# A change to a kernel

A Trainium2 kernel in raw Bass. Each change is traced through the code before it is run; then its result is given, and at the end why.

## The inputs

From the reference program:

~~~python
kernel_name = 'mk_lm_tower_d4_tok_ids512_r4_46eee4'
~~~

The reference program's inputs, by name, type and shape:

~~~text
x: int32 [2, 1024]
L0_tok_feature_table: float32 [121, 37]
L0_tok_special_embed: float32 [4, 128]
L0_tok_W1: float32 [37, 64]
L0_tok_b1: float32 [64]
L0_tok_W2: float32 [64, 128]
L0_tok_b2: float32 [128]
L0_attn_Wq: float32 [128, 128]
L0_attn_bq: float32 [128]
L0_attn_Wk: float32 [128, 128]
L0_attn_bk: float32 [128]
L0_attn_Wv: float32 [128, 128]
L0_attn_bv: float32 [128]
L0_ffn_fc1_w: float32 [512, 128]
L0_ffn_fc1_b: float32 [512]
L0_ffn_fc2_w: float32 [64, 512]
L0_ffn_fc2_b: float32 [64]
L1_attn_w_attn: float32 [128, 1544]
L1_attn_w_proj: float32 [512, 128]
L1_ffn_ln_g: float32 [128]
L1_ffn_ln_b: float32 [128]
L1_ffn_w_r: float32 [8, 128]
L1_ffn_b_r: float32 [8]
L1_ffn_W1: float32 [8, 128, 512]
L1_ffn_b1: float32 [8, 512]
L1_ffn_W2: float32 [8, 512, 128]
L1_ffn_b2: float32 [8, 128]
L2_attn_w_qkv: float32 [384, 128]
L2_attn_w_proj: float32 [128, 128]
L2_attn_b_proj: float32 [128]
L2_ffn_pos_w: float32 [128, 1, 3]
L2_ffn_pos_b: float32 [128]
L2_ffn_qkv_w: float32 [384, 128]
L2_ffn_qkv_b: float32 [384]
L2_ffn_wo_w: float32 [128, 128]
L2_ffn_wo_b: float32 [128]
L3_attn_Lambda_re: float32 [64]
L3_attn_Lambda_im: float32 [64]
L3_attn_B: float32 [64, 128, 2]
L3_attn_C: float32 [128, 64, 2]
L3_attn_D: float32 [128]
L3_attn_log_step: float32 [64]
L3_ffn_gate_w: float32 [128, 16]
L3_ffn_gate_b: float32 [16]
L3_ffn_shared_w1: float32 [128, 192]
L3_ffn_shared_b1: float32 [192]
L3_ffn_shared_w2: float32 [96, 128]
L3_ffn_shared_b2: float32 [128]
L3_ffn_shared_act: float32 [5]
L3_ffn_expert_w1: float32 [16, 128, 192]
L3_ffn_expert_b1: float32 [16, 192]
L3_ffn_expert_w2: float32 [16, 96, 128]
L3_ffn_expert_b2: float32 [16, 128]
L3_ffn_expert_act: float32 [16, 5]
~~~

## The kernel

This version passes the check below. Parts that the changes do not touch are left out, as marked.

~~~python
from contextlib import ExitStack
import numpy as np
import concourse.bass as bass
from concourse import mybir
F32 = mybir.dt.float32
I32 = mybir.dt.int32
ACT = mybir.ActivationFunctionType
ALU = mybir.AluOpType
AX = mybir.AxisListType
P = 128
D = 128
B = 2
S = 1024
N = B * S
TILES = N // P
CH = S // P
BF16 = mybir.dt.bfloat16
VOC = 121
EPS = 1e-5
BANK = 512
# ... lines 21 to 38 left out
CONST_COLS = {"ident": 128, "interp": 128, "pairmean": 128, "one": 128, "pid": 1, "quarter": 4, "order": 16,
              "expand": 256, "ropecos": S, "ropesin": S}
FIRST_CONSTS = sum(CONST_COLS.values()) - 2 * S
def constants():
    out = {}
    out["ident"] = np.eye(P, dtype=np.float32)
    half, pos = D // 2, np.linspace(0.0, 1.0, D, dtype=np.float32) * np.float32(D // 2 - 1)
    i0 = np.clip(np.floor(pos).astype(np.int32), 0, half - 2)
    w = pos - i0.astype(np.float32)
    up = np.zeros((D, half), np.float32)
    up[np.arange(D), i0] += 1.0 - w
    up[np.arange(D), i0 + 1] += w
    out["interp"] = np.repeat(up, 2, axis=1) * np.float32(0.5)
# ... lines 52 to 54 left out
    div = np.float32(2.0 * np.pi) / np.power(np.float32(S), np.arange(0, RET_D, 2, dtype=np.float32) / np.float32(RET_D))
    ang = np.arange(S, dtype=np.float32)[:, None] * div[None, :].astype(np.float32)
# ... lines 57 to 65 left out
QUADS = 4
SCORE_UNITS = 10
SCORES = [("near", 0, 0), ("near", 1, 0), ("mid", 1, 0), ("near", 2, 0), ("far", 2, 0), ("far", 2, 1),
          ("near", 3, 0), ("mid", 3, 0), ("far", 3, 0), ("far", 3, 1)]
def layernorm(nc, m, name, src, dst, dstT, gain=None, shift=None):
    with ExitStack() as ctx:
# ... lines 72 to 78 left out
        halves = [slice(k * HALF, (k + 1) * HALF) for k in range(2)]
# ... lines 80 to 117 left out
        def _(act):
            for g in range(TILES // 4):
# ... lines 120 to 123 left out
                else:
                    act.activation(out, ps[:, g, :], ACT.Identity, bias=shift, scale=gain)
# ... lines 126 to 188 left out
def stage_l0_tables(nc, m, w):
    with ExitStack() as ctx:
# ... lines 191 to 198 left out
        count, absent, diag = sb("count", [VOC, B]), sb("absent", [VOC, B]), sb("diag", [VOC, B, VOC])
# ... lines 200 to 213 left out
        SC = float(D) ** -0.5
# ... lines 215 to 245 left out
        def _(act):
# ... lines 247 to 251 left out
            act.activation(hid[:, :], ps_e[0:64, 0:VOC], ACT.Relu, bias=m.tok_b1[:, 0:1]).then_inc(act_step, 1)
# ... lines 253 to 257 left out
            act.activation(qT[:, :], ps_q[:, 0:VOC], ACT.Identity, bias=m.bq[:, 0:1]).then_inc(act_step, 1)
            act.wait_ge(pe_step, 7)
            act.activation(kT[:, :], ps_k[:, 0:VOC], ACT.Identity, bias=m.bk[:, 0:1]).then_inc(act_step, 1)
            act.wait_ge(dve_step, 14)
            for b in range(B):
                act.activation(prob[:, b, :], ps_s[0:VOC, b * VOC:(b + 1) * VOC], ACT.Exp, bias=nmx[:, b:b + 1],
                               scale=SC).then_inc(act_step, 1)
# ... lines 265 to 287 left out
        def _(dve):
# ... lines 289 to 309 left out
            link(dve.tensor_reduce(count[:, :], m.onehot[:, :].rearrange("p (b n) -> p b n", b=B), AX.X, ALU.add))
            link(dve.tensor_scalar(absent[:, :], count[:, :], 0.0, -BIG, ALU.is_equal, ALU.mult))
# ... lines 312 to 320 left out
            for b in range(B):
                ins = dve.tensor_scalar(vw[:, b, :], v[:, :], count[:, b:b + 1], None, ALU.mult)
# ... lines 323 to 333 left out
def stage_l0_ffn(nc, m, w):
    NP = N // 2
    with ExitStack() as ctx:
# ... lines 337 to 385 left out
        def _(act):
# ... lines 387 to 389 left out
            for i in range(8):
                b, c = i // 4, i % 4
                act.wait_ge(hid_ready, i + 1)
                act.activation(hid[:, c, b * BANK:(b + 1) * BANK], ps_h[:, i % 2, :], ACT.Gelu,
                               bias=m.fc1_b[:, c:c + 1]).then_inc(hid_done, 1)
# ... lines 395 to 423 left out
def l1_gates(nc, m, r):
    with ExitStack() as ctx:
# ... lines 426 to 473 left out
            pool.tensor_copy(r.pick[:, :, :], rows[:, :].unsqueeze(2).broadcast_to([P, RET_H, P])).then_inc(picked, 1)
            pool.tensor_copy(r.pickquad[:, :, :].rearrange("p q (h x) -> p (q h) x", x=32),
                             rows[:, :].unsqueeze(2).broadcast_to([P, RET_H, 32])).then_inc(picked, 1)
        @block.scalar
        def _(act):
            act.wait_ge(dve_step, 2)
            act.activation(u[:, :], w1[:, :], ACT.Exp, scale=-1.0).then_inc(act_step, 1)
            act.wait_ge(dve_step, 3)
            act.activation(lw[:, :], w1[:, :], ACT.Ln).then_inc(act_step, 1)
            for t in range(TILES):
                act.wait_ge(v_ready, t + 1)
                act.activation(r.v[:, t, :, 0:RET_D], ps_v[:, t % 2, :].rearrange("p (h d) -> p h d", h=RET_H), ACT.Copy)\
                   .then_inc(v_done, 1)
                if t == TILES - 5:
                    act.wait_ge(split_step, 2)
                    act.activation(r.Lsplit[32:64, :], rest[32:64, :], ACT.Copy)
        @block.vector
        def _(dve):
            steps = [0]
            def link(ins):
                steps[0] += 1
                ins.then_inc(dve_step, 1)
                dve.wait_ge(dve_step, steps[0])
            dve.wait_ge(gates_ready, 1)
            link(dve.tensor_scalar(x[:, :], ps_l[:, 1, 0:TILES * RET_H], GATE_BIAS, None, ALU.add))
            link(dve.scalar_tensor_tensor(w1[:, :], x[:, :], -1.0, x[:, :], ALU.mult, ALU.max))
            dve.wait_ge(act_step, 1)
            link(dve.tensor_scalar(w1[:, :], u[:, :], 1.0, None, ALU.add))
            dve.wait_ge(act_step, 2)
            link(dve.tensor_scalar(w1[:, :], w1[:, :], -1.0, 1e-30, ALU.add, ALU.max))
            link(dve.reciprocal(w1[:, :], w1[:, :]))
            link(dve.tensor_tensor(lw[:, :], lw[:, :], u[:, :], ALU.mult))
            link(dve.tensor_tensor(lw[:, :], lw[:, :], w1[:, :], ALU.mult))
            link(dve.scalar_tensor_tensor(x[:, :], x[:, :], 0.0, lw[:, :], ALU.min, ALU.subtract))
            dve.wait_ge(v_ones, 2)
            link(dve.tensor_copy(spread[:, :, :].rearrange("p t (k z) -> p t k z", k=3)[:, :, :, 0:RET_H],
                                 x[:, :].rearrange("p (t h) -> p t h", h=RET_H).unsqueeze(2).broadcast_to([P, TILES, 3, RET_H])))
            dve.wait_ge(gates_ready, 2)
            for b in range(B):
                lg = ps_g[0:SPLIT, 2 * b:2 * b + 2, :].rearrange("p g n -> p (g n)")
                to = LT[:, b * S:(b + 1) * S]
                ins = dve.tensor_tensor_scan(to, lg, to, 0.0, ALU.add, ALU.add)
            link(ins)
            dve.wait_ge(v_ones, 3)
            dve.tensor_copy(r.Lsplit[0:SPLIT, :], LT[:, :]).then_inc(split_step, 1)
            dve.wait_ge(split_step, 1)
            dve.tensor_tensor(rest[:, :], LT[:, :], r.Lsplit[0:SPLIT, :], ALU.subtract).then_inc(split_step, 1)
            dve.wait_ge(pe_step, 1)
            link(dve.tensor_copy(r.Lcol[:, :, :].rearrange("p t h -> p (t h)"), ps_l[:, 0, 0:TILES * RET_H]))
            dve.wait_ge(split_step, 2)
            dve.tensor_copy(r.Lsplit[64:SPLIT, :], rest[64:SPLIT, :]).then_inc(split_step, 1)
            dve.wait_ge(split_step, 3)
            dve.tensor_tensor(rest[64:SPLIT, :], rest[64:SPLIT, :], r.Lsplit[64:SPLIT, :], ALU.subtract).then_inc(split_step, 1)
            dve.wait_ge(split_step, 4)
            dve.tensor_copy(r.Lsplit[64:SPLIT, :], rest[64:SPLIT, :])
def l1_heads(nc, m, r):
    FAR, MID, NEAR = 0, 1, 2
    RING = 3
    with ExitStack() as ctx:
        def sb(name, shape, dt=F32):
            return ctx.enter_context(nc.sbuf_tensor(f"l1h_{name}", shape, dt))
        sem = signals(nc, m, "l1h_")
        qk = sb("qk", [P, 2, 2, S])
        faded = sb("faded", [P, 3, 2, S])
        fade = sb("fade", [P, 3, S])
        down, up = sb("down", [P, CH - 1]), sb("up", [P, CH - 1])
        turn = sb("turn", [P, 2, 2, BANK])
        score = sb("score", [P, RING, 4, BANK])
        decay = sb("decay", [P, 2, 4, 2 * P])
        rden = sb("rden", [P, 4, 2])
        yn = m.xn[:, :, :].rearrange("p t d -> p (t d)")[:, 0:2 * 512].rearrange("p (a e n) -> p a e n", a=2, e=2)
        yT = sb("yT", [P, 2, BANK])
        work = ctx.enter_context(nc.psum_tensor("l1h_work", [P, 4, BANK], F32))
        yps = ctx.enter_context(nc.psum_tensor("l1h_y", [P, 2, BANK], F32))
        aux = ctx.enter_context(nc.psum_tensor("l1h_aux", [P, 2, BANK], F32))
        turn_filled, turn_used, turn_step, turned = (sem(x) for x in ("turn_filled", "turn_used", "turn_step", "turned"))
        fade_filled, refs_read, fade_ready, faded_ready = (sem(x) for x in ("fade_filled", "refs_read", "fade_ready", "faded_ready"))
        gap_filled, gap_done, exp_done, decay_ready = (sem(x) for x in ("gap_filled", "gap_done", "exp_done", "decay_ready"))
        qk_filled, squared, masked, av_done = (sem(x) for x in ("qk_filled", "squared", "masked", "av_done"))
        den_step, normed, y_flipped, yT_ready, out_filled, added = (
# ... lines 554 to 601 stand in the diff
                return [(2 * c, 0, 0, "raw"), (2 * c + 1, 1, P, "raw"), (2 * c, 1, 2 * P, NEAR)]
            first = 2 * (c - 1) if kind == "mid" else 2 * p
            level = MID if kind == "mid" else FAR
            return [(first + a, e, a * 2 * P + e * P, level) for a in range(2) for e in range(2)]
        @block.tensor
        def _(pe):
            aux_at = [0]
            def aux_bank():
                k = aux_at[0]
                aux_at[0] += 1
                if k >= 2:
                    pe.wait_ge(*freed(*aux_jobs[k - 2]))
                return aux[:, k % 2, :]
            def turn_(n, k):
                half, kind, part = k // 4, 1 - (k // 2) % 2, k % 2
                b, quad = n // 2, n % 2
# ... lines 618 to 625 stand in the diff
                b, quad, c, pair = n // 2, n % 2, k // 2, k % 2
                bank = aux_bank()
                for x in range(2):
                    ins = pe.matmul(bank[:, x * 256:(x + 1) * 256], r.pick[:, 4 * quad + 2 * pair + x, :],
                                    r.Lsplit[:, b * S + c * 256:b * S + (c + 1) * 256], start=True, stop=True)
                ins.then_inc(gap_filled, 1)
            def flip(n, c):
                pe.wait_ge(normed, 4 * n + c + 1)
                bank = aux_bank()
                for z in range(2):
                    for e in range(2):
                        ins = pe.transpose(bank[:, z * 256 + e * P:z * 256 + (e + 1) * P], yn[:, c % 2, e, z * P:(z + 1) * P], m.ident)
                ins.then_inc(y_flipped, 1)
            def out(n, c):
                pe.wait_ge(yT_ready, 4 * n + c + 1)
                bank = aux_bank()
                for e in range(2):
                    for z in range(2):
                        ins = pe.matmul(bank[:, e * P:(e + 1) * P], yT[:, c % 2, z * 256 + e * P:z * 256 + (e + 1) * P],
                                        m.w_proj1[:, 2 * (n % 2) + z, :], start=(z == 0), stop=(z == 1))
                ins.then_inc(out_filled, 1)
            def scores(n, u):
                kind, c, p = SCORES[u]
                half = c // 2
                if kind == "near":
                    pe.wait_ge(turned, 8 * n + 4 * half + 4)
                    pe.wait_ge(faded_ready, 6 * n + 2 * half + 1)
                elif kind == "mid":
                    pe.wait_ge(faded_ready, 6 * n + 2 * half + 2)
                else:
                    pe.wait_ge(faded_ready, 6 * n + 6)
                if 10 * n + u >= 1:
                    pe.wait_ge(squared, 10 * n + u)
                if kind == "near":
                    regions = [(j, slice((2 * c + e) * P, (2 * c + e + 1) * P), at, level) for j, e, at, level in key_block(kind, c, p)]
                else:
                    regions = [(j, slice(2 * c * P, (2 * c + 2) * P), at, level) for j, e, at, level in key_block(kind, c, p) if e == 0]
                for j, t, at, level in regions:
                    for part in range(2):
                        for head in range(4):
                            lanes = slice(32 * head, 32 * head + 32)
                            k = qk[lanes, 1, part, j * P:(j + 1) * P] if level == "raw" else faded[lanes, level, part, j * P:(j + 1) * P]
                            q = qk[lanes, 0, part, t] if level == "raw" else faded[lanes, level, part, t]
                            ins = pe.matmul(work[:, head, at:at + t.stop - t.start], k, q, start=(part == 0), stop=(part == 1))
                ins.then_inc(qk_filled, 1)
            def values(n, u):
                kind, c, p = SCORES[u]
                b, quad, job = n // 2, n % 2, 10 * n + u
                if kind == "near":
                    pe.wait_ge(masked, 4 * n + c + 1)
                    if 4 * n + c >= 1:
                        pe.wait_ge(normed, 4 * n + c)
                pe.wait_ge(squared, job + 1)
                last = u == SCORE_UNITS - 1 or SCORES[u + 1][1] != c
                blocks = key_block(kind, c, p)
                for head in range(4):
                    for i, (j, e, at, level) in enumerate(blocks):
                        to = (head % 2) * 130 + e * 65
                        ins = pe.matmul(yps[:, head // 2, to:to + 65], score[:, job % RING, head, at:at + P], r.v[:, b * CH + j, 4 * quad + head, :],
                                        start=(kind == "near" and head % 2 == 0 and i == 0),
                                        stop=(last and head % 2 == 1 and i == len(blocks) - 1), skip_group_check=True)
                ins.then_inc(av_done, 1)
            pe.wait_ge(m.s_wproj1, 16)
            work_of = {"turn": turn_, "fade": fade_, "gap": gap, "flip": flip, "out": out, "scores": scores, "values": values}
            for kind, n, k in order():
                if kind in work_of:
                    work_of[kind](n, k)
        @block.vector
        def _(dve):
            aux_at = [0]
            def turn_(n, k, bank):
                half, kind, part = k // 4, 1 - (k // 2) % 2, k % 2
                t = slice(half * BANK, (half + 1) * BANK)
                dve.wait_ge(turn_filled, 8 * n + k + 1)
                if k % 2 == 0 and 8 * n + k >= 2:
                    dve.wait_ge(turned, 8 * n + k)
                dve.tensor_tensor(turn[:, part, 0, :], bank, m.ropecos[:, t], ALU.mult)
                dve.tensor_tensor(turn[:, part, 1, :], bank, m.ropesin[:, t], ALU.mult).then_inc(turn_used, 1)
                if part == 1:
                    dve.wait_ge(turn_used, 8 * n + k + 1)
                    if n >= 1:
                        dve.wait_ge(qk_filled, 10 * (n - 1) + (2 if half == 0 else 7))
# ... lines 708 to 720 stand in the diff
                b, quad, c, pair = n // 2, n % 2, k // 2, k % 2
                dve.wait_ge(gap_filled, 8 * n + k + 1)
                if 4 * n + c >= 2:
                    dve.wait_ge(masked, 4 * n + c - 1)
                for x in range(2):
                    head = 2 * pair + x
                    ins = dve.tensor_tensor(decay[:, c % 2, head, :].rearrange("p (e t) -> p e t", e=2),
                                            bank[:, x * 256:(x + 1) * 256].rearrange("p (e t) -> p e t", e=2),
                                            r.Lcol[:, b * CH + 2 * c:b * CH + 2 * c + 2, 4 * quad + head].unsqueeze(2)
                                            .broadcast_to([P, 2, P]), ALU.subtract)
                ins.then_inc(gap_done, 1)
            def mask(n, c):
                u = [i for i, s in enumerate(SCORES) if s[0] == "near" and s[1] == c][0]
                dve.wait_ge(squared, 10 * n + u + 1)
                dve.wait_ge(decay_ready, 4 * n + c + 1)
                s = score[:, (10 * n + u) % RING, :, 0:2 * P]
                dve.tensor_tensor(s, s, decay[:, c % 2, :, :], ALU.mult).then_inc(masked, 1)
            def norm(n, c):
                u = max(i for i, s in enumerate(SCORES) if s[1] == c)
                dve.wait_ge(av_done, 10 * n + u + 1)
                if 4 * n + c >= 2:
                    dve.wait_ge(y_flipped, 4 * n + c - 1)
                y = yps[:, :, 0:260].rearrange("p a (x e d) -> p a x e d", x=2, e=2)
                rd = rden[:, :, :].rearrange("p (a x) e -> p a x e", a=2)
                dve.tensor_scalar(rd, y[:, :, :, :, RET_D], 1e-6, None, ALU.max).then_inc(den_step, 1)
                dve.wait_ge(den_step, 2 * (4 * n + c) + 1)
                dve.reciprocal(rd, rd).then_inc(den_step, 1)
                dve.wait_ge(den_step, 2 * (4 * n + c) + 2)
                for e in range(2):
                    ins = dve.tensor_tensor(yn[:, c % 2, e, :].rearrange("p (a x d) -> p a x d", a=2, x=2), y[:, :, :, e, 0:RET_D],
                                            rd[:, :, :, e].unsqueeze(3).broadcast_to([P, 2, 2, RET_D]), ALU.mult)
                ins.then_inc(normed, 1)
            def out(n, c, bank):
                dve.wait_ge(out_filled, 4 * n + c + 1)
                if 4 * n + c >= 1:
                    dve.wait_ge(added, 4 * n + c)
                hh = m.h[:, (n // 2) * CH + 2 * c:(n // 2) * CH + 2 * c + 2, :]
                dve.tensor_tensor(hh, hh, bank[:, 0:256].rearrange("p (e d) -> p e d", e=2), ALU.add).then_inc(added, 1)
            dve.wait_ge(m.s_consts, 16)
            on_aux = {"turn": turn_, "fade": fade_, "gap": gap, "out": out}
            for kind, n, k in order():
                if kind in ("turn", "fade", "gap", "flip", "out"):
                    if kind in on_aux:
                        on_aux[kind](n, k, aux[:, aux_at[0] % 2, :])
                    aux_at[0] += 1
                elif kind == "mask":
                    mask(n, k)
                elif kind == "norm":
                    norm(n, k)
        @block.scalar
        def _(act):
            aux_at = [0]
            def scores(n, u):
                job = 10 * n + u
                act.wait_ge(qk_filled, job + 1)
                if job >= RING:
# ... lines 777 to 802 stand in the diff
                act.activation(d, d, ACT.Exp).then_inc(exp_done, 1)
            def flip(n, c, bank):
                act.wait_ge(y_flipped, 4 * n + c + 1)
                if 4 * n + c >= 2:
                    act.wait_ge(out_filled, 4 * n + c - 1)
                act.activation(yT[:, c % 2, :], bank, ACT.Copy).then_inc(yT_ready, 1)
            on_aux = {"fade": fade_, "flip": flip}
            for kind, n, k in order():
                if kind in ("turn", "fade", "gap", "flip", "out"):
                    if kind in on_aux:
                        on_aux[kind](n, k, aux[:, aux_at[0] % 2, :])
                    aux_at[0] += 1
                elif kind == "scores":
                    scores(n, k)
                elif kind == "decay":
                    decay_(n, k)
        @block.gpsimd
        def _(pool):
            def decay_(n, c):
                pool.wait_ge(exp_done, 4 * n + c + 1)
                g = decay[:, c % 2, :, :].rearrange("p h (e t) -> p (h e) t", e=2)
                pool.affine_select(out=g, in_=g, compare_op=ALU.is_ge, fill=0.0, base=0, pattern=[[0, 8], [1, P]],
                                   channel_multiplier=-1).then_inc(decay_ready, 1)
            def copy(n, group):
# ... lines 827 to 833 stand in the diff
                for kind in ((1, 0) if level != FAR else (1 - half,)):
                    for part in range(2):
                        if level == FAR:
                            t = slice(half * BANK, (half + 1) * BANK)
                            x, f, y = qk[:, kind, part, t], fade[:, FAR, t], faded[:, FAR, part, t]
                        else:
                            def lanes(a):
                                return a[:, half * BANK:(half + 1) * BANK].rearrange("p (g two c) -> p two g c", two=2, c=span)[:, 1 - kind]
                            x, f, y = lanes(qk[:, kind, part, :]), lanes(fade[:, level, :]), lanes(faded[:, level, part, :])
                        ins = pool.tensor_tensor(y, x, f, ALU.mult)
                ins.then_inc(faded_ready, 1)
            for kind, n, k in order():
                if kind == "decay":
                    decay_(n, k)
                elif kind == "copy":
                    copy(n, k)
def router(nc, m, r, name, E, wrT, extra):
    G = E + extra
    with ExitStack() as ctx:
        def sb(x, shape, dt=F32):
            return ctx.enter_context(nc.sbuf_tensor(f"{name}_{x}", shape, dt))
        sem = signals(nc, m, f"{name}_")
        lg, left, pick, kept = (sb(x, [P, TILES, E]) for x in ("lg", "left", "pick", "kept"))
        mx = sb("mx", [P, 3, TILES])
        ps_l = ctx.enter_context(nc.psum_tensor(f"{name}_ps_l", [P, BANK], F32))
        logits, exps, dve_step = sem("logits"), sem("exps"), sem("dve_step")
        block = ctx.enter_context(nc.Block())
        @block.tensor
        def _(pe):
            pe.wait_ge(r.s_router, r.n_router)
            pe.matmul(ps_l[:, 0:TILES * E].rearrange("p (t e) -> p t e", e=E), m.one[0:1, :],
                      r.b_r[:, :].unsqueeze(1).broadcast_to([1, TILES, E]), start=True, stop=False)
            for t in range(TILES):
                ins = pe.matmul(ps_l[:, t * E:(t + 1) * E], r.hT[:, t * P:(t + 1) * P], wrT, start=False, stop=(t == TILES - 1))
            ins.then_inc(logits, 1)
        @block.scalar
        def _(act):
            act.wait_ge(dve_step, 7)
            act.activation(r.gates[:, :, 0:E], lg[:, :, :], ACT.Exp).then_inc(exps, 1)
        @block.vector
        def _(dve):
            steps = [0]
            def link(ins):
                steps[0] += 1
                ins.then_inc(dve_step, 1)
                dve.wait_ge(dve_step, steps[0])
            def wide(x):
                return x.unsqueeze(2).broadcast_to([P, TILES, E])
            def take(k):
                link(dve.tensor_reduce(mx[:, k, :], left[:, :, :], AX.X, ALU.max))
                link(dve.tensor_tensor(pick[:, :, :], left[:, :, :], wide(mx[:, k, :]), ALU.is_equal))
                link(dve.tensor_tensor(pick[:, :, :], pick[:, :, :], order, ALU.mult))
                link(dve.tensor_reduce(mx[:, 2, :], pick[:, :, :], AX.X, ALU.max))
                link(dve.tensor_tensor(pick[:, :, :], pick[:, :, :], wide(mx[:, 2, :]), ALU.is_equal))
            order = m.order[:, 16 - E:16].unsqueeze(1).broadcast_to([P, TILES, E])
            dve.wait_ge(logits, 1)
            link(dve.tensor_copy(left[:, :, :].rearrange("p t e -> p (t e)"), ps_l[:, 0:TILES * E]))
            take(0)
            link(dve.tensor_tensor(lg[:, :, :], left[:, :, :], wide(mx[:, 0, :]), ALU.subtract))
            dve.tensor_copy(kept[:, :, :], pick[:, :, :])
            link(dve.scalar_tensor_tensor(left[:, :, :], pick[:, :, :], -BIG, left[:, :, :], ALU.mult, ALU.add))
            take(1)
            link(dve.tensor_tensor(kept[:, :, :], kept[:, :, :], pick[:, :, :], ALU.add))
            dve.wait_ge(exps, 1)
            link(dve.tensor_tensor(r.gates[:, :, 0:E], r.gates[:, :, 0:E], kept[:, :, :], ALU.mult))
            link(dve.tensor_reduce(mx[:, 0, :], r.gates[:, :, 0:E], AX.X, ALU.add))
            link(dve.reciprocal(mx[:, 0, :], mx[:, 0, :]))
            link(dve.tensor_tensor(r.gates[:, :, 0:E], r.gates[:, :, 0:E], wide(mx[:, 0, :]), ALU.mult))
            if extra:
                dve.memset(r.gates[:, :, E:G], 1.0)
def l1_experts(nc, m, r):
    E, GROUPS = 8, 4
    UNITS = 2 * GROUPS
    LOOPS = E // 2
    with ExitStack() as ctx:
        def sb(name, shape, dt=F32):
            return ctx.enter_context(nc.sbuf_tensor(f"l1e_{name}", shape, dt))
        sem = signals(nc, m, "l1e_")
        w1, w2, b1 = sb("w1", [P, 2, 512]), sb("w2", [P, 2, 4, D]), sb("b1", [P, 2, 4])
        gT, b2 = sb("gT", [E, N]), sb("b2", [E, D])
# ... lines 914 to 940 left out
        def _(pe):
            def up(it, u):
# ... lines 943 to 951 left out
            def down(it, u):
# ... lines 953 to 968 left out
            up(0, 0)
# ... lines 970 to 977 left out
            with pe.Fori(0, LOOPS - 1) as it:
                for u in range(UNITS):
                    up(it, u + 1)
                    down(it, u)
            for u in range(UNITS):
                if u + 1 < UNITS:
                    up(LOOPS - 1, u + 1)
                down(LOOPS - 1, u)
        @block.scalar
        def _(act):
# ... lines 988 to 992 left out
            with act.Fori(0, LOOPS) as it:
                for u in range(UNITS):
                    act.wait_ge(down_ready, FROM + it * UNITS + max(u - 1, 0))
                    for c in range(4):
                        act.wait_ge(up_ready, FROM + (it * (UNITS * 4) + (4 * u + c + 1)))
                        act.activation(hid[:, u % 2, c, :], ps_u[:, c, :], ACT.Gelu, bias=b1[:, u // 4, c:c + 1]).then_inc(hid_ready, 1)
# ... lines 999 to 1039 left out
def stage_l2_attn(nc, m, w):
    H, HW, ROLL = 8, 16, 32
    GROUPS = TILES // 4
    with ExitStack() as ctx:
# ... lines 1044 to 1058 left out
        oT = sb("oT", [P, S])
        y = sb("y", [P, H, 8, HW])
        yT = sb("yT", [P, S + ROLL])
# ... lines 1062 to 1075 left out
        def _(pe):
# ... lines 1077 to 1088 left out
            for g in range(GROUPS):
# ... lines 1090 to 1103 left out
                for l in range(8):
                    ins = pe.transpose(ps_y[:, l // 4, (l % 4) * P:(l % 4 + 1) * P], oT[:, l:S:8], m.ident)
# ... lines 1106 to 1118 left out
        def _(act):
# ... lines 1120 to 1122 left out
            act.activation(prime[:, :], m.pid, ACT.Exp, scale=-1.0)
# ... lines 1124 to 1126 left out
            for g in range(GROUPS):
                b = g // 2
                act.wait_ge(normed, g + 1)
                act.activation(e[:, :, :, :], s[:, :, :, :], ACT.Exp, scale=float(HW) ** -0.5).then_inc(exps, 1)
                act.wait_ge(o_turned, g + 1)
                if g % 2 == 0:
                    if b >= 1:
                        act.wait_ge(spread, b)
                    act.activation(oT[:, S - ROLL:S], ps_t[:, 0:ROLL], ACT.Copy)
                    act.activation(oT[:, 0:BANK - ROLL], ps_t[:, ROLL:BANK], ACT.Copy).then_inc(oT_in, 1)
                else:
                    act.activation(oT[:, BANK - ROLL:S - ROLL], ps_t[:, :], ACT.Copy).then_inc(oT_in, 1)
# ... lines 1139 to 1148 left out
                to = yT[:, ROLL:ROLL + S].rearrange("p (k h r) -> p k h r", h=H, r=8)
                for half in range(2):
                    act.activation(to[:, 0:15, 4 * half:4 * half + 4, :], of[:, half, 0:15, :, :], ACT.Copy)
                    place = (to[:, 15, 0:4, :] if half == 0 else yT[:, 0:ROLL].rearrange("p (h r) -> p h r", r=8))
# ... lines 1153 to 1230 left out
def topk_prepare(nc, m, r, w):
    with ExitStack() as ctx:
# ... lines 1233 to 1279 left out
        def _(dve):
# ... lines 1281 to 1288 left out
            for b in range(B):
                a, z = b * S, (b + 1) * S
# ... lines 1291 to 1295 left out
def topk_attend(nc, m, r):
    SC = float(D) ** -0.5
# ... lines 1298 to 1300 left out
    with ExitStack() as ctx:
# ... lines 1302 to 1308 left out
        left = sb("left", [P, 4, S])
        ex = sb("ex", [P, 4, S])
# ... lines 1311 to 1314 left out
        ps_s = ctx.enter_context(nc.psum_tensor("ta_ps_s", [P, 2, S], F32))
        ps_t = ctx.enter_context(nc.psum_tensor("ta_ps_t", [P, S], F32))
# ... lines 1317 to 1328 left out
        def place(eng, pair):
            at = Core()
            at.pair, at.item0, at.tile0 = pair, pair * PAIR, pair * 2
            at.key0 = [(pair + k) // (PAIRS // B) * S for k in range(2)]
# ... lines 1333 to 1346 left out
        def projected(seq, k):
            kind, grp, half = [(0, 0, 0), (0, 1, 0), (1, 0, 0), (1, 0, 1), (1, 1, 0), (1, 1, 1), (0, 0, 1), (0, 1, 1)][k]
            tokens = slice(seq * S + half * BANK, seq * S + (half + 1) * BANK)
# ... lines 1350 to 1352 left out
        def _(pe):
            def project(seq, k, bank):
                kind, grp, tokens = projected(seq, k)
                return pe.matmul(bank, r.wpad[:, kind, grp, :], r.xc[:, tokens], start=True, stop=True)
# ... lines 1357 to 1366 left out
            def step(at, i, last):
# ... lines 1368 to 1393 left out
                if i < FIRST and i % 2 == 0:
                    if i >= 2:
                        pe.wait_ge(late_v_done, i // 2)
                    for k in range(2):
                        t, out = slice(S + (i + k) * P, S + (i + k + 1) * P), ps_o[:, (2 + k) * P:(3 + k) * P]
# ... lines 1399 to 1426 left out
        def _(act):
            def fetch_values(tile):
                act.activation(vseq[:, :, :, 0:TW + 1], r.v[:, bass.ds(tile, CH), :, :], ACT.Copy).then_inc(v_in, 1)
            def copy_projection(seq, k, bank):
                kind, grp, tokens = projected(seq, k)
                return act.activation((qT, kT)[kind][:, grp, tokens], bank, ACT.Identity, bias=r.bpad[:, kind, grp:grp + 1])
            def all_exp(at, i):
                act.wait_ge(first_out, at.item0 + (i + 1))
                act.nop(nofuse=True)
                act.activation(ex[:, i % 4, :], ps_s[:, i % 2, :], ACT.Exp, bias=ntop[:, i % 4:i % 4 + 1], scale=SC).then_inc(s_free, 1)
            def turn(at, i):
                act.wait_ge(turned, at.item0 + (i + 1))
                act.activation(exT[:, i % 2, :, :].rearrange("p j q -> p (j q)"), ps_t[:, :], ACT.Copy).then_inc(exT_in, 1)
            def step(at, i, last):
# ... lines 1441 to 1443 left out
                if i < PAIR or not last:
                    act.wait_ge(left_ready, n + 1)
                    act.activation(left[:, i % 4, :], left[:, i % 4, :], ACT.Exp, bias=ntop[:, i % 4:i % 4 + 1], scale=SC).then_inc(left_exp, 1)
# ... lines 1447 to 1452 left out
                if 1 <= i <= PAIR or (i > PAIR and not last):
                    turn(at, i - 1)
# ... lines 1455 to 1467 left out
            act.activation(prime[:, :], m.pid, ACT.Exp, scale=-1.0)
# ... lines 1469 to 1548 left out
def ssm_memory(nc, m, ctx):
# ... lines 1550 to 1553 left out
    r.cos, r.sin, r.fade = sb("cos", [P, S]), sb("sin", [P, S]), sb("fade", [P, 1])
# ... lines 1555 to 1558 left out
def ssm_prepare(nc, m, r, w, sp_loads, act_loads, w_first, w_turn):
    ST = SSM_ST
    with ExitStack() as ctx:
# ... lines 1562 to 1566 left out
        names = ("step angle turns r half sh sr c s a b den t1 t2 gr gi magr pc ps").split()
        v = {name: small[:, i:i + 1] for i, name in enumerate(names)}
        power = sb("power", [P, 2, 12])
        tmp = sb("tmp", [P, 2, S // 2])
# ... lines 1571 to 1597 left out
        def _(act):
# ... lines 1599 to 1601 left out
            act.activation(v["step"], r.par[:, 2:3], ACT.Exp).then_inc(act_step, 1)
            act.wait_ge(act_step, 1)
            act.activation(r.fade[:, :], r.par[:, 0:1], ACT.Exp, scale=v["step"]).then_inc(act_step, 1)
# ... lines 1605 to 1610 left out
            act.activation(r.w2[:, ST:P], ps_b[:, 0:ST], ACT.Copy, scale=-1.0)
# ... lines 1612 to 1632 left out
        def _(dve):
# ... lines 1634 to 1641 left out
            link(dve.tensor_scalar(v["turns"], v["angle"], 1.0 / TWO_PI, ROUND, ALU.mult, ALU.add))
            link(dve.tensor_scalar(v["turns"], v["turns"], ROUND, None, ALU.subtract))
            link(dve.scalar_tensor_tensor(v["r"], v["turns"], -TWO_PI_HI, v["angle"], ALU.mult, ALU.add))
            link(dve.scalar_tensor_tensor(v["r"], v["turns"], -(TWO_PI - TWO_PI_HI), v["r"], ALU.mult, ALU.add))
            link(dve.tensor_scalar(v["r"], v["r"], PI_BELOW, -PI_BELOW, ALU.min, ALU.max))
            link(dve.tensor_scalar(v["half"], v["r"], 0.5, None, ALU.mult))
# ... lines 1648 to 1654 left out
            link(dve.tensor_scalar(v["a"], power[:, 0, 0:1], r.fade[:, 0:1], 1.0, ALU.mult, ALU.subtract))
            link(dve.tensor_tensor(v["b"], power[:, 1, 0:1], r.fade[:, 0:1], ALU.mult))
# ... lines 1657 to 1680 left out
def ssm_run(nc, m, r):
    JOBS = N // BANK
    with ExitStack() as ctx:
# ... lines 1684 to 1695 left out
        def _(pe):
# ... lines 1697 to 1702 left out
            for j in range(JOBS):
# ... lines 1704 to 1709 left out
                for t in range(4):
                    c = slice(t * P, (t + 1) * P)
# ... lines 1712 to 1716 left out
        def _(dve):
# ... lines 1718 to 1721 left out
            for j in range(JOBS):
                k, c = j % 2, slice((j % 2) * BANK, (j % 2 + 1) * BANK)
# ... lines 1724 to 1730 left out
                dve.tensor_tensor_scan(y[:, j, :], r.fade[:, 0:1].broadcast_to([P, BANK]), z[:, k, :], start, ALU.mult, ALU.add)\
# ... lines 1732 to 1740 left out
        def _(pool):
            for j in range(JOBS):
                k, c = j % 2, slice((j % 2) * BANK, (j % 2 + 1) * BANK)
# ... lines 1744 to 1748 left out
def stage_l3_ffn(nc, m, w):
    G = L3_E + 1
    with ExitStack() as ctx:
# ... lines 1752 to 1757 left out
        r.bias = sb("bias", [L3_I, 2, G])
# ... lines 1759 to 1778 left out
def l3_expert_scalars(nc, m, r):
    G = L3_E + 1
    with ExitStack() as ctx:
# ... lines 1782 to 1794 left out
        def _(act):
            act.wait_ge(dve_step, 1)
            act.activation(ex[:, :, :], size[:, :, :], ACT.Exp, scale=-1.0).then_inc(act_step, 1)
# ... lines 1798 to 1800 left out
        def _(dve):
# ... lines 1802 to 1815 left out
            dve.tensor_copy(r.bias[:, 0, :], ps[0:L3_I, 0:G])
            dve.tensor_tensor(r.bias[:, 1, :], ps[0:L3_I, G:2 * G], shift[0:L3_I, :], ALU.add)
# ... lines 1818 to 1821 left out
def l3_experts(nc, m, r, w):
# ... lines 1823 to 1825 left out
    with ExitStack() as ctx:
# ... lines 1827 to 1830 left out
        gate, sig, up_, te = (sb(x, [L3_I, GROUPS, BANK]) for x in ("gate", "sig", "up", "te"))
# ... lines 1832 to 1864 left out
        def _(pe):
            def up(it, u):
# ... lines 1867 to 1875 left out
            def down(it, u):
# ... lines 1877 to 1891 left out
            up(0, 0)
# ... lines 1893 to 1900 left out
            up(0, 1)
            up(0, 2)
            with pe.Fori(0, LOOPS) as it:
                for u in range(UNITS):
                    up(it, u + 3)
                    down(it, u)
            up(LOOPS, 3)
            for u in range(GROUPS):
                down(LOOPS, u)
        @block.scalar
        def _(act):
            def fetch(it, u):
# ... lines 1913 to 1915 left out
                act.activation(gate[:, g, :], ps_g[0:L3_I, u % 2, :], ACT.Identity, bias=r.bias[:, 0, bass.ds(e, 1)]).then_inc(g_out, 1)
                act.wait_ge(u_ready, FROM + n + 1)
                act.nop(nofuse=True)
                act.activation(up_[:, g, :], ps_u[0:L3_I, u % 2, :], ACT.Identity, bias=r.bias[:, 1, bass.ds(e, 1)]).then_inc(u_out, 1)
            def sigmoid(it, u):
# ... lines 1921 to 1923 left out
                act.activation(sig[:, g, :], gate[:, g, :], ACT.Sigmoid, scale=r.raw_act[0:L3_I, bass.ds(e, 1), 0]).then_inc(sig_ready, 1)
# ... lines 1925 to 1987 left out
def tower_memory(nc, m, ctx):
# ... lines 1989 to 1991 left out
    at, part = 0, {}
    for name, width in CONST_COLS.items():
        part[name] = m.consts[:, at:at + width]
        at += width
# ... lines 1996 to 2046 left out
def kernel(**inputs):
    import concourse.bacc as _bacc
    from concourse.bass_utils import run_bass_kernel_spmd as _run
# ... lines 2050 to 2055 left out
    out = nc.dram_tensor("out_0_dram", (B, S, D), F32, kind="ExternalOutput").ap()
# ... lines 2057 to 2059 left out
~~~

## The check

Each version is built for the chip and then run in the instruction-level simulator with its race detector on. The run must end, and the outputs must be finite and agree with the reference within bounds. A version can fail by a data race, a semaphore race, a deadlock, NaN or inf, wrong values, a read of memory that it has not written, or a refusal by the build. The simulator fills memory that was never written with NaN and refuses most reads of bytes that still belong to an earlier tile.

## Change 1, to the kernel above

~~~diff
--- before.py
+++ after.py
@@ -554,48 +554,51 @@
             sem(x) for x in ("den_step", "normed", "y_flipped", "yT_ready", "out_filled", "added"))
         block = ctx.enter_context(nc.Block())
         def order():
-            def turns(n, half):
-                return [("turn", n, 4 * half + k) for k in range(4)] if n < QUADS else []
-            def fades(n):
-                return [("fade", n, 0), ("fade", n, 1)] if n < QUADS else []
-            def gaps(n, c):
-                return [("gap", n, 2 * c), ("gap", n, 2 * c + 1), ("decay", n, c)] if n < QUADS else []
-            def copies(n, *groups):
-                return [("copy", n, g) for g in groups] if n < QUADS else []
-            def tail(n, c, kind):
-                return [(kind, n, c)] if n >= 0 else []
-            yield from gaps(0, 0)
-            yield from turns(0, 0)
-            yield from fades(0)
-            yield from copies(0, 0, 1)
-            yield from gaps(0, 1)
-            yield from turns(0, 1)
-            yield from copies(0, 2, 3)
-            after = {
-                0: lambda n: [("mask", n, 0)] + tail(n - 1, 3, "norm") + copies(n, 4, 5) + tail(n - 1, 2, "out"),
-                1: lambda n: [("mask", n, 1)] + tail(n, 0, "norm") + tail(n - 1, 3, "flip") + gaps(n, 2),
-                2: lambda n: turns(n + 1, 0)[0:2] + tail(n, 0, "flip") + tail(n - 1, 3, "out"),
-                3: lambda n: [("mask", n, 2)] + tail(n, 1, "norm") + turns(n + 1, 0)[2:4] + tail(n, 0, "out"),
-                4: lambda n: tail(n, 1, "flip") + gaps(n, 3),
-                5: lambda n: fades(n + 1),
-                6: lambda n: [("mask", n, 3)] + tail(n, 2, "norm") + copies(n + 1, 0, 1) + tail(n, 1, "out"),
-                7: lambda n: turns(n + 1, 1)[0:2],
-                8: lambda n: tail(n, 2, "flip") + turns(n + 1, 1)[2:4] + gaps(n + 1, 0),
-                9: lambda n: copies(n + 1, 2, 3) + gaps(n + 1, 1),
-            }
+            def on(n, *events):
+                return [(kind, n, k) for kind, k in events] if 0 <= n < QUADS else []
+            first = {0: [("gap", 2), ("gap", 3), ("decay", 1), ("turn", 4)], 1: [("turn", 5), ("turn", 6), ("fade", 1)],
+                     2: [("turn", 7), ("copy", 2), ("copy", 3), ("fade", 2)]}
+            def before_values(n, u):
+                return {
+                    0: lambda: on(n, ("mask", 0)) + (on(n, ("gap", 3), ("decay", 1)) if n else on(n, *first[0][0:3])),
+                    1: lambda: on(n, ("mask", 1), ("gap", 5), ("decay", 2)),
+                    2: lambda: on(n + 1, ("turn", 0)),
+                    3: lambda: on(n, ("mask", 2)) + on(n + 1, ("turn", 1)),
+                    4: lambda: on(n + 1, ("turn", 2)) + on(n, ("gap", 7), ("decay", 3)),
+                    5: lambda: on(n + 1, ("turn", 3)),
+                    6: lambda: on(n, ("mask", 3)) + on(n + 1, ("fade", 0), ("copy", 0), ("copy", 1)),
+                    7: lambda: on(n + 1, ("turn", 4)),
+                    8: lambda: on(n + 1, ("turn", 5)),
+                    9: lambda: on(n + 1, ("turn", 6), ("gap", 1), ("decay", 0)),
+                }[u]()
+            def after_values(n, u):
+                return {
+                    0: lambda: on(n - 1, ("norm", 3)) + on(n, ("gap", 4)) + (on(n, ("turn", 4)) if n == 0 else on(n, ("fade", 2))),
+                    1: lambda: on(n, ("norm", 0)) + on(n - 1, ("flip", 3)) + (on(n, *first[1]) if n == 0 else on(n, ("copy", 4), ("copy", 5))),
+                    2: lambda: on(n, ("flip", 0)) + on(n - 1, ("out", 3)) + (on(n, *first[2], ("copy", 4), ("copy", 5)) if n == 0 else []),
+                    3: lambda: on(n, ("norm", 1), ("out", 0), ("gap", 6)),
+                    4: lambda: on(n, ("flip", 1)),
+                    5: lambda: on(n, ("out", 1)),
+                    6: lambda: on(n, ("norm", 2)) + on(n + 1, ("fade", 1)),
+                    7: lambda: on(n, ("flip", 2)),
+                    8: lambda: on(n, ("out", 2)) + on(n + 1, ("gap", 0)),
+                    9: lambda: on(n + 1, ("turn", 7), ("gap", 2), ("copy", 2), ("copy", 3)),
+                }[u]()
+            yield from on(0, *[("turn", k) for k in range(4)], ("gap", 0), ("gap", 1), ("decay", 0), ("fade", 0), ("copy", 0), ("copy", 1))
             for n in range(QUADS + 1):
                 for u in range(SCORE_UNITS if n < QUADS else 3):
                     if n < QUADS:
                         yield "scores", n, u
+                        yield from before_values(n, u)
                     if n * SCORE_UNITS + u >= 1 and (n < QUADS or u == 0):
                         yield ("values",) + divmod(n * SCORE_UNITS + u - 1, SCORE_UNITS)
                     if n < QUADS:
-                        yield from after[u](n)
+                        yield from after_values(n, u)
                     else:
-                        yield from (tail(n - 1, 3, "norm") + tail(n - 1, 2, "out"), tail(n - 1, 3, "flip"), tail(n - 1, 3, "out"))[u]
+                        yield from on(n - 1, (("norm", "flip", "out")[u], 3))
         aux_jobs = [job for job in order() if job[0] in ("turn", "fade", "gap", "flip", "out")]
         def freed(kind, n, k):
-            return {"turn": (turn_used, 8 * n + k + 1), "fade": (fade_ready, n + 1), "gap": (gap_done, 8 * n + k + 1),
+            return {"turn": (turn_used, 8 * n + k + 1), "fade": (fade_ready, 3 * n + k + 1), "gap": (gap_done, 8 * n + k + 1),
                     "flip": (yT_ready, 4 * n + k + 1), "out": (added, 4 * n + k + 1)}[kind]
         def key_block(kind, c, p):
             if kind == "near":
@@ -618,8 +621,8 @@
                 lanes = m.w_attn[:, kind * HD + quad * 256:kind * HD + (quad + 1) * 256].rearrange("p (c two) -> p two c", two=2)
                 pe.matmul(aux_bank(), lanes[:, part, :], m.xnT[:, b * S + half * BANK:b * S + (half + 1) * BANK],
                           start=True, stop=True).then_inc(turn_filled, 1)
-            def fade_(n, half):
-                b = n // 2
+            def fade_(n, k):
+                b, half = n // 2, k % 2
                 pe.matmul(aux_bank(), r.pickquad[:, n % 2, :], r.Lsplit[:, b * S + half * BANK:b * S + (half + 1) * BANK],
                           start=True, stop=True).then_inc(fade_filled, 1)
             def gap(n, k):
@@ -708,13 +711,15 @@
                         dve.wait_ge(faded_ready, 6 * (n - 1) + 5 + half)
                     dve.tensor_tensor(qk[:, kind, 0, t], turn[:, 0, 0, :], turn[:, 1, 1, :], ALU.subtract).then_inc(turned, 1)
                     dve.tensor_tensor(qk[:, kind, 1, t], turn[:, 1, 0, :], turn[:, 0, 1, :], ALU.add).then_inc(turned, 1)
-            def fade_(n, half, bank):
-                dve.wait_ge(fade_filled, 2 * n + half + 1)
-                if half == 0 and n >= 1:
-                    dve.wait_ge(fade_ready, n)
-                first, count = (P, 3) if half == 0 else (0, 4)
-                to = slice(0, 3) if half == 0 else slice(3, 7)
-                at = bank.rearrange("p (i t) -> p i t", t=P)[:, first // P:4, 0]
+            def fade_(n, k, bank):
+                if k == 2:
+                    return
+                dve.wait_ge(fade_filled, 3 * n + k + 1)
+                if n >= 1:
+                    dve.wait_ge(fade_ready, 3 * n)
+                first = 1 - k
+                to = slice(0, 3) if k == 0 else slice(3, 7)
+                at = bank.rearrange("p (i t) -> p i t", t=P)[:, first:4, 0]
                 dve.tensor_scalar(down[:, to], at, -0.5, None, ALU.mult)
                 dve.tensor_scalar(up[:, to], at, 0.5, None, ALU.mult).then_inc(refs_read, 1)
             def gap(n, k, bank):
@@ -777,26 +782,28 @@
                     act.wait_ge(av_done, job - RING + 1)
                 width = 384 if SCORES[u][0] == "near" else BANK
                 act.activation(score[:, job % RING, :, 0:width], work[:, :, 0:width], ACT.Square, scale=float(RET_D) ** -0.5).then_inc(squared, 1)
-            def fade_(n, half, bank):
-                act.wait_ge(refs_read, 2 * n + 2)
-                if half == 0 and n >= 1:
+            def fade_(n, k, bank):
+                half, t0 = k % 2, (k % 2) * BANK
+                act.wait_ge(fade_filled, 3 * n + k + 1)
+                act.wait_ge(refs_read, 2 * n + min(k + 1, 2))
+                if n >= 1:
                     act.wait_ge(faded_ready, 6 * n)
-                far = act.activation
-                t0 = half * BANK
-                ref = {0: 3, 1: 1 + 4 * half}
-                if half == 0:
-                    far(fade[:, FAR, 0:BANK], bank, ACT.Exp, bias=up[:, 3:4], scale=-0.5)
-                else:
-                    far(fade[:, FAR, BANK:S], bank, ACT.Exp, bias=down[:, 3:4], scale=0.5)
-                far(fade[:, MID, t0:t0 + 256], bank[:, 0:256], ACT.Exp, bias=up[:, ref[1]:ref[1] + 1], scale=-0.5)
-                far(fade[:, MID, t0 + 256:t0 + 512], bank[:, 256:512], ACT.Exp, bias=down[:, ref[1]:ref[1] + 1], scale=0.5)
+                def toward(level, a, width, ref):
+                    act.activation(fade[:, level, t0 + a:t0 + a + width], bank[:, a:a + width], ACT.Exp, bias=up[:, ref:ref + 1], scale=-0.5)
+                def past(level, a, width, ref):
+                    return act.activation(fade[:, level, t0 + a:t0 + a + width], bank[:, a:a + width], ACT.Exp, bias=down[:, ref:ref + 1],
+                                          scale=0.5)
+                if k == 2:
+                    act.activation(fade[:, FAR, 0:BANK], bank, ACT.Exp, bias=up[:, 3:4], scale=-0.5).then_inc(fade_ready, 1)
+                    return
+                if k == 1:
+                    past(FAR, 0, BANK, 3)
+                toward(MID, 0, 256, 1 + 4 * half)
+                past(MID, 256, 256, 1 + 4 * half)
                 for g in range(2):
-                    k = 4 * half + 2 * g
-                    far(fade[:, NEAR, t0 + g * 256:t0 + g * 256 + P], bank[:, g * 256:g * 256 + P], ACT.Exp, bias=up[:, k:k + 1], scale=-0.5)
-                    ins = far(fade[:, NEAR, t0 + g * 256 + P:t0 + (g + 1) * 256], bank[:, g * 256 + P:(g + 1) * 256], ACT.Exp,
-                              bias=down[:, k:k + 1], scale=0.5)
-                if half == 1:
-                    ins.then_inc(fade_ready, 1)
+                    toward(NEAR, g * 256, P, 4 * half + 2 * g)
+                    ins = past(NEAR, g * 256 + P, P, 4 * half + 2 * g)
+                ins.then_inc(fade_ready, 1)
             def decay_(n, c):
                 act.wait_ge(gap_done, 8 * n + 2 * c + 2)
                 d = decay[:, c % 2, :, :]
@@ -827,7 +834,7 @@
                 half, level = [(0, NEAR), (0, MID), (1, NEAR), (1, MID), (0, FAR), (1, FAR)][group]
                 last_read = [1, 2, 6, 7, 9, 9][group]
                 span = {NEAR: P, MID: 2 * P, FAR: 4 * P}[level]
-                pool.wait_ge(fade_ready, n + 1)
+                pool.wait_ge(fade_ready, 3 * n + (1, 1, 2, 2, 3, 2)[group])
                 pool.wait_ge(turned, 8 * n + 4 * half + 4)
                 if n >= 1:
                     pool.wait_ge(qk_filled, 10 * (n - 1) + last_read + 1)
~~~

### Trace

1. Hunks in order.
 - `order()`: new sequence of turn, fade, gap, decay, copy, mask, norm, flip and out jobs around `scores` and `values`; all five engines iterate it. `fade` now has k = 0, 1, 2.
 - `freed`: the fade entry becomes `(fade_ready, 3 * n + k + 1)`; it touches the reuse of the two `aux` banks.
 - PE `fade_`: half = k % 2, one matmul per k, `fade_filled` three per n.
 - DVE `fade_`: k = 2 returns; waits on `fade_filled` and `fade_ready`; writes `down`/`up`, `refs_read` two per n.
 - ACT `fade_`: waits on `fade_filled`, `refs_read`, `faded_ready`; writes `fade`; `fade_ready` three per n.
 - Pool `copy`: new `fade_ready` target per group.

2. Event sequence for n=0. Prologue: turn0-3, gap0, gap1, decay0, fade0, copy0, copy1. Then:
 - u0: scores0, mask0, gap2, gap3, decay1, turn4 (is turn4 included? `first[0][0:3]` stops before it), no values, then gap4, turn4.
 - u1: scores1, mask1, gap5, decay2, values0, norm0, turn5, turn6, fade1.
 - u2: scores2, turn0', values1, flip0, turn7, copy2, copy3, fade2, copy4, copy5.
 - u3: scores3, mask2, turn1', values2, norm1, out0, gap6.
 - u4: scores4, turn2', gap7, decay3, values3, flip1.
 - u5: scores5, turn3', values4, out1.
 - u6: scores6, mask3, fade0', copy0', copy1', values5, norm2, fade1'.
 - u7: scores7, turn4', values6, flip2.
 - u8: scores8, turn5', values7, out2, gap0'.
 - u9: scores9, turn6', gap1', decay0', values8, turn7', gap2', copy2', copy3'.
 For n=1: u0 gives mask0, gap3, decay1, values(0,9), norm(0,3), gap4, fade2; u1 gives mask1, gap5, decay2, values0, norm0, flip(0,3), copy4, copy5; u2 gives out(0,3). Every kind appears once per n, k increasing, so the cumulative counts match.

3. Do scores units have their inputs? SCORES[2] = near c=1? No: the list is near0, near1, mid1, near2, far2, far2, near3, mid3, far3, far3.
 - scores1 (near, c=1, half 0) needs `turned` 8n+4 and `faded_ready` 6n+1: copy0.
 - scores2 (mid 1) needs 6n+2: copy1, in the prologue.
 - scores3 (near 2, half 1) needs `turned` 8 and `faded_ready` 6n+3: copy2, with turns 4-7 issued by u2. PE reaches scores3 after fade1 and fade2, so copy2 can complete.
 - scores4 (far) needs 6n+6: copy5, after fade2. Pool has copy4 and copy5 before it.
 For n=1, copy4 and copy5 are in u1's after_values and fade2 in u0's, both before scores4. No missing producer.

4. Does the `masked` ring of `decay` stay safe? DVE `gap` k=4 of n=0 (c=2) waits `masked >= 4n+c-1 = 1`: mask0, issued on DVE before gap4. gap6 (c=3) waits masked 2: mask1, earlier. gap0' (4n+c=4) waits masked 3: mask2, earlier. gap2' (5) waits 4: mask3 in u6, earlier. gap4' (6) waits 5: mask(1,0) in u0 before it. mask(n,c) waits `decay_ready` 4n+c+1: mask1 needs decay1, in ACT order at u0. ACT decay1 waits `gap_done` 4, and DVE gap3 follows mask0. mask0 needs squared 1 and decay_ready 1, both earlier. mask(1,1) needs decay1 at u0; good. mask2 at u3 needs decay2, issued at u1. mask3 at u6 needs decay3 at u4. mask(n+1,0) needs decay0' at u9 of n. All earlier.

5. Does `decay` gap wait also cover ACT and Pool accesses? The mask waits `decay_ready`, and mask precedes the new gap's write through `masked`; Pool's select precedes mask. Closed by `dve.wait_ge(decay_ready, 4 * n + c + 1)`.

6. Bank reuse: `aux_bank` waits on the freed condition of job k-2 before the matmul. Is the fade condition true only after all readers of the bank? For k=0, `fade_ready` 3n+1 comes on the last ACT activation of fade 0, and ACT waits `refs_read` 2n+1, so DVE's reads are over. Earlier ACT activations in the same fade read the same bank with no increment; ACT executes in order on a strict FIFO and the last one completes after. The old code had a single increment for both halves, on the last instruction of half 1. For k=1 ACT waits 2n+2; for k=2 DVE reads nothing. Closed.

 DVE and ACT concurrent reads of the fade bank: DVE reads `at`, ACT waits `refs_read` first, and the increment is on DVE's second read. The first DVE read precedes it in the FIFO. No collision.

7. Do DVE's and ACT's bank indices stay aligned? Both count turn, fade, gap, flip and out in `aux_at`. DVE `fade_` with k=2 returns inside, and `aux_at[0] += 1` still runs. Aligned with PE, which calls `aux_bank()` for each of the five kinds.

8. PE deadlock check of aux waits: job i waits for job i-2 to be freed by DVE or ACT. n=0 aux list: turn0, turn1, turn2, turn3, gap0, gap1, fade0, gap2, gap3, gap4, turn4, gap5, turn5, turn6, fade1, turn0', flip0, turn7, fade2, turn1', out0, gap6, turn2', gap7, flip1, turn3', out1, fade0', fade1', turn4', flip2, ...
 - gap3 waits on fade0 (ACT), which needs only refs_read 1 and fade_filled 1; it precedes scores0 on ACT.
 - gap4 waits on gap2 freed. DVE gap2 follows mask0, which needs scores0 squared and decay_ready 1. Available.
 - turn4 waits on gap3; gap5 waits on gap4 freed: DVE needs masked 1.
 - turn5 waits on turn4; PE then does values0 before it: masked 1, squared 1.
 - turn6 waits on gap5 freed. DVE order is mask1, gap5, norm0, so mask1 needs squared 2 (scores1, done on PE) and decay_ready 2 (ACT decay1 after gap3). ACT order: scores0, decay1, scores1, decay2. ACT scores1 is behind decay1, which needs gap_done 4. Available.
 - fade1 waits on turn5 freed: DVE norm0 precedes turn5, needing av_done 1, and values0 is earlier on PE.
 - turn0' waits on turn6 freed.
 - flip0 needs normed 1 and fade1 freed (`fade_ready` 2). ACT: decay2 before fade1 needs gap_done 6; gap5 done. Available.
 - turn7 waits on turn0' freed. DVE turn0' comes after fade1 on DVE. turn0' has `8n+k>=2` with k%2==0: `turned >= 8`.

9. Here DVE turn0' (n=1, k=0) waits `turned, 8 * n + k` = 8. `turned` gets two per odd k, so 8 means turns 1, 3, 5 and 7 of n=0 all done. Yet turn(1,0) stands in u2's before_values, and turn(0,7) in u2's after_values of n=0. On DVE's in-order queue turn(1,0) is reached while turns 1, 3 and 5 are done: `turned` = 6. The wait `if k % 2 == 0 and 8 * n + k >= 2: dve.wait_ge(turned, 8 * n + k)` needs 8, and only DVE's own later turn(0,7) raises it.

10. Recheck the list. `first[2]` is `[("turn", 7), ("copy", 2), ("copy", 3), ("fade", 2)]`, yielded by after_values(0, 2) as `on(n, *first[2], ...)`. before_values(0, 2) is `on(n + 1, ("turn", 0))`, and `yield from before_values(n, u)` comes before it. The count of `turned` is confirmed by `pe.wait_ge(turned, 8 * n + 4 * half + 4)`: eight per n. Is there another incrementer of `turned`? The printed lines increment it only on the two `qk` writes under `if part == 1`. With turn(0,6) already executed into `turn[:, 0]`, turn(1,0) would also overwrite that part, and the wait is what stops it.

 So DVE blocks at turn(1,0) with `turned` = 6. PE blocks too: turn7 is two aux jobs after turn(1,0) and waits `turn_used` 9. No engine can proceed to raise `turned`.

11. Remaining places, briefly. For n=0, `kind = 1 - (k // 2) % 2` for turns 6 and 7 gives the q half 1, never produced. For n≥1, turn7 of n+1 sits in u9, before turn0 of n+2 in the next u2, so the crossing arises only at n=0. The ACT and Pool fade counts: `copy` targets 3n + (1, 1, 2, 2, 3, 2) match NEAR/MID of half 0 after k=0, half 1 after k=1, FAR first half after k=2, FAR second half after k=1. In-place reuse of `fade` waits `faded_ready >= 6 * n`. These show nothing met earlier: the race candidates before u2 closed in steps 4 to 7.

12. Forecast: the vector queue waits on its own later instruction at turn(1,0), with `turned` at 6 against a required 8. This is certain on every schedule, since DVE's program order is fixed, and the run should stop in a deadlock during quad 0's unit 2.

Verdict before the run: it deadlocks (chance of passing: 3 in 100).

### Result

The version deadlocked.

~~~text
DeadlockException: Deadlock detected!
simulate(): machine quiescent with 15 timeline(s) still parked — deadlock:
  Core 0: DVE waits for PE, PE waits for DVE.
  The program has branches, so an instruction said to be still to come may never run.
  Core 0: DVE is stuck at I-3046 (EventSemaphore, just before kernel.py:705): l1h_turn_filled (Sem142) is 8 and must be >= 9. PE I-1229 (Matmult, kernel.py:622) would add 1, but PE is stuck at it; 23 more instructions would add to it.
  Core 0: PE is stuck at I-1229 (Matmult, kernel.py:622): l1h_turn_used (Sem143) is 7 and must be >= 9. DVE I-3048 (TensorTensor, kernel.py:706) would add 1, but comes 2 instructions after I-3046, where DVE is stuck; 24 more instructions would add to it.
  Core 0: SP is stuck at I-4008 (EventSemaphore, just before kernel.py:1039): barrier_Pool_Activation_PE_DVE_
~~~

## Trying a fix

Step 9 found that the two turns cross; DVE, parked at turn(1,0), needs `turn_filled` 9, but PE's eight fills include turn(1,0) and omit turn(0,7); PE at turn(0,7) needs `turn_used` 9 against 7. `order()` must yield turn(0,7) before turn(1,0); moving it into `first[1]` suffices for every engine.

~~~diff
--- before.py
+++ after.py
@@ -557,6 +557,6 @@
             def on(n, *events):
                 return [(kind, n, k) for kind, k in events] if 0 <= n < QUADS else []
-            first = {0: [("gap", 2), ("gap", 3), ("decay", 1), ("turn", 4)], 1: [("turn", 5), ("turn", 6), ("fade", 1)],
-                     2: [("turn", 7), ("copy", 2), ("copy", 3), ("fade", 2)]}
+            first = {0: [("gap", 2), ("gap", 3), ("decay", 1), ("turn", 4)], 1: [("turn", 5), ("turn", 6), ("turn", 7), ("fade", 1)],
+                     2: [("copy", 2), ("copy", 3), ("fade", 2)]}
             def before_values(n, u):
                 return {
~~~

With turn(0,7) in unit 1, `turned` reaches 8 and `turn_filled` 9 before DVE needs them. The moved job shifts the `aux` banks: turn(0,7) waits on turn(0,5), fade1 on turn(0,6), turn(1,0) on turn(0,7), flip(0,0) on fade1, fade2 on turn(1,0). Each is freed by earlier work. Later quads already yield turns in order. The remaining risk is a fault in the new fade or copy counts hidden by the early stop. Chance of passing: 88 in 100.

The patched version passed the check.

The run confirms that with turn(0,7) in `first[1]` the kernel ends and passes; it was not run on a chip. The patch cures the fault, since PE's turn fills again come in target order. It gives up only turn(0,7)'s place in unit 2 of quad 0; copy 2, copy 3 and fade 2 stay there. No later quad needs mending, as the turn 7 of each comes in unit 9 of the quad before it, ahead of the next quad's turn 0. Step 9 found that the two turns cross, but not the `turn_filled` wait, which the messages show.

## Why change 1 failed

A cumulative target for one job, such as `8 * n + k + 1`, holds only when the jobs of that kind with lower targets, and no later ones, are issued before it, across quads too. The rule comes from the code: the semaphore counts increments and does not know which turn made them.

In the passing kernel `turns(0, 1)` stood in the prologue, ahead of `turns(n + 1, 0)`, so the order held.

A chip would hang too: the Trainium skill's page on debugging hangs lists an unsatisfiable set of semaphore waits as a usual cause.

The trace in hindsight. The forecast of a deadlock was right. Step 9 decided it by finding turn(1,0) ahead of turn(0,7), and step 10's remark about PE's `turn_used` wait holds.

Step 1's "all five engines iterate it" is false: four blocks of `l1_heads` do, for PE, DVE, ACT and Pool. Step 2's "so the cumulative counts match" is false, because turn(1,0) is issued eighth with a target of nine. Step 3's "so copy2 can complete" is false too: copy 2 waits for `turned` 8, which needs turn(0,7), and PE stops there before scores3.

Step 12's "waits on its own later instruction" names the wrong wait; the count of 6 in steps 9 and 10 is right, but they pass over the wait before it. `dve.wait_ge(turn_filled, 8 * n + k + 1)` comes first, and PE must raise it. The `turned` wait, 6 against 8, would block next but was not reached.

To carry over. When a schedule interleaves jobs of two iterations and waits use cumulative targets such as `8 * n + k + 1`, check that the jobs a target counts are issued before any later job of that kind, across iterations and not just within one, and test an engine's first unmet wait before later ones.
